# A change to a kernel

A Trainium2 kernel in raw Bass. Each change is traced through the code before it is run; then its result is given, and at the end why.

## The inputs

From the reference program:

~~~python
kernel_name = 'mk_prb_d2_jaxref_r8_5a176e'
~~~

The reference program's inputs, by name, type and shape:

~~~text
L0_attn_x: float32 [8, 256, 128]
L0_attn_norm_g: float32 [128]
L0_attn_norm_b: float32 [128]
L0_attn_f_Win: float32 [512, 128]
L0_attn_f_convw: float32 [256, 1, 4]
L0_attn_f_convb: float32 [256]
L0_attn_f_Wx: float32 [40, 256]
L0_attn_f_Wdt: float32 [256, 8]
L0_attn_f_bdt: float32 [256]
L0_attn_f_Alog: float32 [256, 16]
L0_attn_f_D: float32 [256]
L0_attn_f_Wout: float32 [128, 256]
L0_attn_b_Win: float32 [512, 128]
L0_attn_b_convw: float32 [256, 1, 4]
L0_attn_b_convb: float32 [256]
L0_attn_b_Wx: float32 [40, 256]
L0_attn_b_Wdt: float32 [256, 8]
L0_attn_b_bdt: float32 [256]
L0_attn_b_Alog: float32 [256, 16]
L0_attn_b_D: float32 [256]
L0_attn_b_Wout: float32 [128, 256]
L0_ffn_W1: float32 [8, 128, 512]
L0_ffn_b1: float32 [8, 512]
L0_ffn_W2: float32 [8, 512, 128]
L0_ffn_b2: float32 [8, 128]
L0_ffn_Wr: float32 [128, 8]
L0_ffn_br: float32 [8]
L0_ffn_gamma: float32 [128]
L0_ffn_beta: float32 [128]
L1_attn_norm1_w: float32 [128]
L1_attn_norm2_w: float32 [128]
L1_attn_g_wq: float32 [128, 128]
L1_attn_g_kv_down: float32 [128, 32]
L1_attn_g_k_up: float32 [32, 32]
L1_attn_g_v_up: float32 [32, 32]
L1_attn_g_wo: float32 [128, 128]
L1_attn_l_wq: float32 [128, 128]
L1_attn_l_wk: float32 [128, 32]
L1_attn_l_wv: float32 [128, 32]
L1_attn_l_wo: float32 [128, 128]
L1_ffn_Wg: float32 [128, 8]
L1_ffn_W1: float32 [8, 128, 512]
L1_ffn_W2: float32 [8, 512, 128]
~~~

## The kernel

This version passes the check below. Parts that the changes do not touch are left out, as marked.

~~~python
from contextlib import ExitStack
import concourse.bass as bass
from concourse import mybir
from concourse.bass import ds
F32 = mybir.dt.float32
BF16 = mybir.dt.bfloat16
F16 = mybir.dt.float16
U32 = mybir.dt.uint32
ALU = mybir.AluOpType
ACT = mybir.ActivationFunctionType
AX = mybir.AxisListType
P = 128
D = 128
SEQS, SEQ = 8, 256
TOK = SEQS * SEQ
TILES = TOK // P
INNER = 256
HALVES = INNER // P
STATES = 16
RANK = 8
TAPS = 4
LN_EPS = 1e-5
RMS_EPS = 1e-6
EXPERTS = 8
HIDDEN = 512
CHUNKS = HIDDEN // P
HEADS, KV, HD = 16, 4, 8
GROUP = HEADS // KV
LAT = 32
WINDOW = 32
VW = 32
CAP = SEQ // EXPERTS
COLS = 512
PAIRS = TOK // COLS
STEPS = 2 * PAIRS
ALL = STEPS * STATES
UNITS = 2 * HALVES
GATE_STATE = 4
DEEP = 3
C_BANKS = 2
PAIRS0 = 2 * SEQS
GROUPS = 2 * SEQS // 2
GT = TILES // 4
QH, KH = GT * HEADS, GT * KV
RING = 4
NPAR = TAPS + 3 + STATES
XROWS = 3 * 2 * STATES + RANK
DT_ROW = 3 * 2 * STATES
PACK = HIDDEN + CHUNKS + HIDDEN
PACK1 = 2 * HIDDEN
R_BASE = 1
MASKED = -30000.0
SIGNALS = [
# ... lines 54 to 73 left out
def timeline():
    def events(words):
        names = [word.rstrip("0123456789") for word in words.split()]
        return [(name, *(int(c) for c in word[len(name):])) for name, word in zip(names, words.split())]
    order = events("A00 S00 A01 S01 B00 A02 S02 B01 C00 A03 S03 B02 C01 T00 B03 C02 T01 C03 T02 T03 "
                   "gate0 gate1 gate2 bias up0")
    readers = list(order)
    tensor = {5: "T10", 6: "u00 T11", 7: "u01 T12", 8: "z00 T13", 9: "z01", 11: "x0", 13: "dt00", 15: "dt01"}
    others = {0: "A10 A11", 1: "A12 A13", 2: "S10 S11", 3: "S12 S13 B10 B11", 4: "C10 C11 B12 B13", 5: "T10 C12 C13",
              6: "u00 T11", 7: "u01 T12", 8: "z00 T13", 9: "z01", 11: "x0", 12: "mid0", 13: "dt00", 15: "dt01 setup"}
    for p in range(PAIRS0):
        if p + 1 < PAIRS0:
            order.append(("up", p + 1))
        order += events(tensor.get(p, "")) + [("down", p)]
        readers += [("down", p)] + events(others.get(p, ""))
    start = len(order)
    for g in range(STEPS):
        slots = {}
        if g:
            slots[8] = ("finish", g - 1)
        if g + 1 < STEPS:
            slots.update({0: ("u", g + 1, 0), 3: ("u", g + 1, 1), 5: ("z", g + 1, 0), 6: ("z", g + 1, 1), 10: ("x", g + 1),
                          11: ("mid", g + 1), 12: ("dt", g + 1, 0), 13: ("dt", g + 1, 1)})
        for j in range(STATES):
            order.append(("spread", g * STATES + j))
            if j in slots:
                order.append(slots[j])
            order.append(("state", g * STATES + j))
    order.append(("end",))
    order.append(("finish", STEPS - 1))
    rest = [ev for ev in order[start:] if ev[0] != "spread"]
    k = 0
    while k + 1 < len(rest):
        if rest[k][0] != "state" and rest[k + 1][0] == "state":
            rest[k], rest[k + 1] = rest[k + 1], rest[k]
            k += 1
        k += 1
    return order, readers + rest
ORDER, READERS = timeline()
STAGE = {kind: {ev: n for n, ev in enumerate(ev for ev in (ORDER if kind == "T" else READERS) if ev[0] == kind)}
         for kind in "ASBCT"}
SIDE = {ev: n for n, ev in enumerate(ev for ev in ORDER if ev[0] in ("gate", "u", "z", "x", "dt", "finish"))}
def attention_timeline():
    slots = {}
    def put(at, *ev):
        slots.setdefault(at, []).append(ev)
# ... lines 120 to 136 left out
        first = [ev for ev in here if ev[0] == "turn"]
# ... lines 138 to 140 left out
BLOCKS = ((0, 0), (1, 1), (0, 1))
UNITS1 = 2 * SEQS * len(BLOCKS) * KV // 2
AT_ORDER, AT_READERS = attention_timeline()
FILL = AT_READERS[:AT_READERS.index(("unit", 0))]
assert set(FILL) == set(AT_ORDER[:len(FILL)])
AT_ORDER, AT_READERS = AT_ORDER[len(FILL):], AT_READERS[len(FILL):]
FILL_AT = {e: FILL[2 * (e - 1):2 * e if e < EXPERTS - 1 else None] for e in range(1, EXPERTS)}
TURN = {ev: n for n, ev in enumerate(ev for ev in FILL + AT_ORDER if ev[0] in ("turn", "back"))}
PREP = {ev: n for n, ev in enumerate(ev for ev in FILL + AT_ORDER if ev[0] in ("T", "L", "Q", "K", "O1", "O2"))}
def build(nc, a, out):
    with ExitStack() as ctx:
        def sb(name, shape, dt=F32):
            return ctx.enter_context(nc.sbuf_tensor(name, shape, dt))
        sem = {name: ctx.enter_context(nc.semaphore(name)) for name in SIGNALS}
        ps = ctx.enter_context(nc.psum_tensor("ps", [P, 8, 512], F32))
# ... lines 156 to 165 left out
        ident = sb("ident", [P, P])
        cols = sb("cols", [P, 4])
        par = sb("par", [P, 2, HALVES, NPAR])
        diagD = sb("diagD", [P, 2, HALVES, P])
# ... lines 170 to 173 left out
        def sb(name, shape, dt=F32):
            return l0.enter_context(nc.sbuf_tensor(name, shape, dt))
# ... lines 176 to 180 left out
        u_s = sb("u_s", [P, 2, HALVES, COLS])
        z_s = sb("z_s", [P, 2, HALVES, COLS])
        dt = sb("dt", [P, 2, HALVES, COLS])
        dtu = sb("dtu", [P, 2, HALVES, COLS])
        dt_a = sb("dt_a", [P, COLS])
        dt_b = sb("dt_b", [P, COLS])
        dtr = sb("dtr", [P, COLS])
        bc = sb("bc", [96, 2, COLS], BF16)
        bc_rest = sb("bc_rest", [96, COLS])
        bc_mid = sb("bc_mid", [96, COLS], BF16)
        b_sb = sb("b_sb", [P, DEEP, COLS])
        w_r = sb("w_r", [P, EXPERTS])
        br = sb("br", [SEQS, EXPERTS])
        b2 = sb("b2", [EXPERTS, D])
        gb = sb("gb", [P, 2, D])
        small = sb("small", [SEQS, 16, EXPERTS])
        iota8 = sb("iota8", [SEQS, EXPERTS])
# ... lines 198 to 202 left out
        cw = sb("cw", [P, 2 * SEQS])
        seqstat = sb("seqstat", [P, 2, 4, 2])
        e0 = ExitStack()
        wbuf = e0.enter_context(nc.sbuf_tensor("wbuf", [P, RING, PACK], F32))
        hT = e0.enter_context(nc.sbuf_tensor("hT", [P, 2, CHUNKS, SEQ], F32))
        e0.close()
        drive = sb("drive", [P, DEEP * HALVES, COLS])
        decay = sb("decay", [P, DEEP * HALVES, COLS])
        h = sb("h", [P, UNITS, COLS])
        hc = sb("hc", [P, DEEP * HALVES, COLS])
        yg = sb("yg", [P, HALVES, COLS])
        l0.close()
        def sb(name, shape, dt=F32):
            return ctx.enter_context(nc.sbuf_tensor(name, shape, dt))
        rope = sb("rope", [P, 2, 2, 2 * D])
        rope_k = sb("rope_k", [P, 2, 2, GT * KV * HD])
# ... lines 219 to 246 left out
        xe = sb("xe", [P, SEQS, EXPERTS, CAP])
        eo = slot[:].rearrange("p t e c -> p (t e c)")[:, 0:SEQS * 2 * D].rearrange("p (b s d) -> p b s d", b=SEQS, s=2)
        probs = sb("probs", [P, 3, KV, COLS])
        wbuf1 = sb("wbuf1", [P, RING, PACK1])
        hT1 = probs[:].rearrange("p n g c -> p (n g c)")[:, 0:2 * CHUNKS * SEQ].rearrange("p (r c n) -> p r c n", r=2, c=CHUNKS)
        heads = moe
        B_BANK, C_BANK, Y_BANK, SIDE_BANK = 0, 1, 3, 7
        PREP_BANK, TURN_BANK, AV_BANK = 6, 7, 4
        BACK_BANK = TURN_BANK
        side = ps[:, SIDE_BANK, :]
        block = ctx.enter_context(nc.Block())
        def after(eng, name, count):
            if not (isinstance(count, int) and count <= 0):
                eng.wait_ge(sem[name], count)
        def seqs(t):
            return t.rearrange("p (b t) -> p b t", t=SEQ)
        def both(ring, slot):
            return ring[:, HALVES * slot:HALVES * slot + HALVES]
        def over_halves(t):
            return t.unsqueeze(1).broadcast_to([P, HALVES, COLS])
        @block.sync
        def _(sp):
            for k in range(4):
                rows = slice(4 * k, 4 * k + 4)
                sp.dma_start(x_sb[:, rows], a["x"].rearrange("(t p) d -> p t d", p=P)[:, rows]) \
                    .then_inc(sem[f"x_loaded{k}"], 16)
            sp.dma_start(ident[:], a["ident"]).then_inc(sem["consts_loaded"], 16)
            sp.dma_start(cols[:], a["cols"]).then_inc(sem["consts_loaded"], 16)
            sp.dma_start(par[:], a["par"]).then_inc(sem["consts_loaded"], 16)
# ... lines 276 to 286 left out
            for p in range(PAIRS0):
                after(sp, "e0_down", p - RING + 1)
                e = sp.value_load(index[p // 2:p // 2 + 1, p % 2:p % 2 + 1], min_val=0, max_val=EXPERTS - 1)
                sp.dma_start(wbuf[:, p % RING], a["pack0"][ds(e, 1)].rearrange("e p n -> p (e n)")) \
                    .then_inc(sem[f"expert_loaded{p % RING}"], 16)
            sp.wait_ge(sem["side_free"], SIDE["dt", STEPS - 1, 1] + 1)
            for dst, name in ((rope, "rope"), (rope_k, "rope_k"), (masks, "masks"), (ident16, "ident16"), (w_q, "w_q"), (w_kvd, "w_kvd"),
                              (w_kvu, "w_kvu"), (w_kv, "w_kv"), (w_o, "w_o"), (w_g, "w_g"), (tri, "tri")):
# ... lines 295 to 306 left out
        def _(pool):
            pool.memset(halfc[:], -0.5).then_inc(sem["halfconst"], 1)
            pool.memset(ones8[:], 1.0).then_inc(sem["halfconst"], 1)
            pool.wait_ge(sem["halfconst"], 2)
            def rstd(use):
                after(pool, "var_done", use + 1)
                pool.tensor_tensor(stat[:, 3], stat[:, 2], halfc[:], ALU.pow).then_inc(sem["pow_done"], 1)
            def drive_state(N):
                after(pool, "b_copied", N + 1)
                after(pool, "scan_done", N - DEEP + 1)
                pool.tensor_tensor(both(drive, N % DEEP), dtu[:, N // STATES % 2], over_halves(b_sb[:, N % DEEP]), ALU.mult) \
                    .then_inc(sem["drive_ready"], 1)
            for ev in READERS:
                if ev[0] == "B":
                    rows = slice(4 * ev[2], 4 * ev[2] + 4)
                    pool.wait_ge(sem["ln_var"], STAGE["B"][ev] + 1)
                    pool.tensor_tensor(stat[:, 3, rows], stat[:, 2, rows], halfc[:, rows], ALU.pow).then_inc(sem["ln_pow"], 1)
                elif ev[0] == "state":
                    N = ev[1]
                    if N == 0:
                        pool.wait_ge(sem["dtu_ready"], HALVES)
                        drive_state(0)
                        drive_state(1)
                    if N + 2 < ALL:
                        if (N + 2) % STATES == 0:
                            pool.wait_ge(sem["dtu_ready"], HALVES * ((N + 2) // STATES + 1))
                        drive_state(N + 2)
                elif ev[0] == "dt":
                    _, g, half = ev
                    n = HALVES * g + half
                    pool.wait_ge(sem["dt_ready"], n + 1)
                    pool.wait_ge(sem["u_ready"], g + 1)
                    after(pool, "drive_ready", STATES * (g - 1))
                    pool.tensor_tensor(dtu[:, g % 2, half], dt[:, g % 2, half], u_s[:, g % 2, half], ALU.mult) \
                        .then_inc(sem["dtu_ready"], 1)
                elif ev[0] == "down" and ev[1] % 2:
                    b = ev[1] // 2
                    pool.wait_ge(sem["ln0_var"], b + 1)
                    pool.tensor_tensor(seqstat[:, b % 2, 3], seqstat[:, b % 2, 2], halfc[:, 0:2], ALU.pow) \
                        .then_inc(sem["ln0_pow"], 1)
            rstd(0)
            pool.wait_ge(sem["normed"], 1)
            pool.memset(v_ring[:], 0.0).then_inc(sem["ones_ready"], 1)
            pool.wait_ge(sem["ones_ready"], 1)
            pool.memset(v_ring[:, :, :, :, HD:HD + 1], 1.0).then_inc(sem["ones_ready"], 1)
            for ev in FILL + AT_READERS:
                if ev[0] == "rms":
                    rows = slice(GT * (ev[1] % 4), GT * (ev[1] % 4 + 1))
                    pool.wait_ge(sem["rms_var"], ev[1] + 1)
                    pool.tensor_tensor(stat[:, 3, rows], stat[:, 2, rows], halfc[:, rows], ALU.pow).then_inc(sem["rms_pow"], 1)
        @block.scalar
        def _(act):
            act.preload_act_table_set("natural_log_exp_and_others")
            def norm_part(ev):
# ... lines 361 to 365 left out
                elif kind == "T":
                    act.wait_ge(sem["ln_turned"], STAGE["T"][ev] + 1)
                    if use == 0:
                        act.activation(xnT[:, toks], ps[:, k], ACT.Copy).then_inc(sem["ln_copied"], 1)
                    else:
                        act.activation(xmT[:, toks], ps[:, 6], ACT.Identity,
                                       scale=cols[:, 0:1], bias=cols[:, 1:2]).then_inc(sem["ln_copied"], 1)
            def gelu(p):
                after(act, "e0_down", p - 1)
                for c in range(CHUNKS):
                    act.wait_ge(sem["e0_up"], 2 * p + c // 2 + 1)
                    act.activation(hT[:, p % 2, c], ps[:, 2 * (p % 2) + c // 2, (c % 2) * SEQ:(c % 2 + 1) * SEQ], ACT.Gelu,
                                   bias=wbuf[:, p % RING, HIDDEN + c:HIDDEN + c + 1]).then_inc(sem["e0_gelu"], 1)
            def side_part(ev):
# ... lines 380 to 386 left out
                elif kind == "z" and half == 0:
                    after(act, "gated", g - 1)
                    act.activation(z_s[:, g % 2, 0], side, ACT.Copy).then_inc(sem["side_free"], 1)
                elif kind == "z":
                    act.activation(z_s[:, g % 2, 1], side, ACT.Silu).then_inc(sem["side_free"], 1)
                    act.wait_ge(sem["side_free"], SIDE["z", g, 0] + 1)
                    act.activation(z_s[:, g % 2, 0], z_s[:, g % 2, 0], ACT.Silu).then_inc(sem["z_ready"], 1)
                    act.wait_ge(sem["side_free"], SIDE["u", g, 1] + 1)
                    act.activation(u_s[:, g % 2], conv[:], ACT.Silu).then_inc(sem["u_ready"], 1)
                    if g:
                        act.preload_act_table_set("natural_log_exp_and_others")
                elif kind == "x":
                    act.activation(dtr[DT_ROW:DT_ROW + RANK], ps[DT_ROW:DT_ROW + RANK, SIDE_BANK], ACT.Copy) \
                        .then_inc(sem["dtr_ready"], 1)
                    after(act, "c_spread", STATES * (g - 1))
                    act.activation(bc[:, g % 2], ps[0:96, SIDE_BANK], ACT.Copy).then_inc(sem["hi_ready"], 1)
                else:
                    n = HALVES * g + half
# ... lines 405 to 413 left out
                    act.activation(dt_a[:], dt_a[:], ACT.Ln, bias=1.0).then_inc(sem["dt_ln"], 1)
            def mid(g):
                act.wait_ge(sem["side_free"], SIDE["x", g] + 1)
                after(act, "bc_ready", g)
                act.activation(bc_mid[:], bc_rest[:], ACT.Copy).then_inc(sem["mid_ready"], 1)
            def copy_b(N):
                after(act, "b_spread", N + 1)
                after(act, "drive_ready", N - DEEP + 1)
                act.activation(b_sb[:, N % DEEP], ps[:, B_BANK], ACT.Copy).then_inc(sem["b_copied"], 1)
            def state(N):
                g, j = N // STATES, N % STATES
                lo = 0 if g >= PAIRS else 1
                if j == 0:
                    act.wait_ge(sem["dt_ready"], HALVES * (g + 1))
                    act.wait_ge(sem["a_ready"], 1)
                if N == 0:
                    act.wait_ge(sem["ln0_added"], SEQS)
                    copy_b(0)
                    copy_b(1)
                for half in range(HALVES):
                    turned = N - PAIRS * STATES
                    if N == 0:
                        act.wait_ge(sem["zero_cols"], 1)
                    elif 0 <= turned < DEEP:
                        act.wait_ge(sem["zero_cols"], 2 + turned)
                    after(act, "scan_done", N - DEEP + 1)
                    act.activation(seqs(decay[:, 2 * (N % DEEP) + half])[:, :, lo:lo + SEQ - 1],
                                   seqs(dt[:, g % 2, half])[:, :, lo:lo + SEQ - 1],
                                   ACT.Exp, scale=negA[:, g // PAIRS, half, j:j + 1]).then_inc(sem["decay_ready"], 1)
                    if half == 0 and N + 2 < ALL:
                        copy_b(N + 2)
            def gate():
                act.wait_ge(sem["gate_step"], 2)
                act.activation(small[:, 2], small[:, 1], ACT.Exp).then_inc(sem["gate_act"], 1)
                act.wait_ge(sem["gate_step"], 6)
                act.activation(small[:, 9, 0:1], small[:, 8, 0:1], ACT.Exp).then_inc(sem["gate_act"], 1)
            for ev in READERS:
# ... lines 451 to 469 left out
            for k in range(4):
                act.wait_ge(sem["turned"], k + 1)
                act.activation(xnT[:, k * 512:(k + 1) * 512], ps[:, k], ACT.Copy).then_inc(sem["turned_copied"], 1)
            act.wait_ge(sem["r_dve"], R_BASE + 2)
            act.activation(route[:, 1], route[:, 0], ACT.Exp).then_inc(sem["r_act"], 1)
# ... lines 475 to 478 left out
            def prepare(ev):
# ... lines 480 to 493 left out
                elif kind == "L":
                    act.wait_ge(sem["prep_ready"], PREP[ev] + 1)
                    act.activation(latT[:, cols_k], ps[0:LAT, PREP_BANK], ACT.Copy).then_inc(sem["prep_free"], 1)
                elif kind == "K":
                    act.wait_ge(sem["prep_ready"], PREP[ev] + 1)
                    act.wait_ge(sem["ones_ready"], 2)
                    after(act, "av_done", 2 * len(BLOCKS) * (G - 1))
                    act.activation(v_ring[:, r, :, :, 0:HD],
                                   ps[:, PREP_BANK, 0:GT * 2 * KV * HD].rearrange("p (t c) -> p t c", t=GT)[:, :, KV * HD:]
                                   .rearrange("p t (g d) -> p t g d", d=HD), ACT.Copy).then_inc(sem["v_ready"], 1)
                elif kind == "sqr":
                    act.wait_ge(sem["roped"], G + 1)
# ... lines 506 to 521 left out
                elif kind == "O1":
                    act.wait_ge(sem["prep_ready"], PREP[ev] + 1)
                    act.activation(xmT[:, cols_k], ps[:, PREP_BANK], ACT.Copy).then_inc(sem["prep_free"], 1)
            for e in range(EXPERTS):
                for c in range(CHUNKS):
# ... lines 527 to 540 left out
            def exps(U):
                t = U // 2
                heads_u = slice(2 * (U % 2), 2 * (U % 2) + 2)
                act.wait_ge(sem["scores_ready"], U + 1)
                after(act, "av_done", t - 2)
                if t >= 3 * SEQS and BLOCKS[t % 3] == (0, 1):
                    keys, width = slice(P - WINDOW, P), GROUP * WINDOW
                else:
                    keys, width = slice(0, P), COLS
                act.activation(probs[keys, t % 3, heads_u, 0:width], ps[keys, heads_u, 0:width], ACT.Exp,
                               scale=HD ** -0.5).then_inc(sem["probs_ready"], 1)
            def copy_av(n):
                act.wait_ge(sem["av_done"], 3 * (n // 2) + (3 if n % 2 else 1))
                if n >= 2:
                    act.wait_ge(sem["turn_q"], TURN["back", n - 2] + 1)
                act.activation(avT[:, n % 2], ps[:, AV_BANK + n % 2], ACT.Copy).then_inc(sem["av_copied"], 1)
            for ev in AT_READERS:
                if ev[0] == "unit":
# ... lines 559 to 564 left out
        def _(dve):
            def setup():
                dve.wait_ge(sem["consts_loaded"], 48)
                dve.tensor_tensor(spreadf[:], ident[0:96, 0:32], ident[0:96, 32:64], ALU.add).then_inc(sem["spread_ready"], 1)
                dve.wait_ge(sem["spread_ready"], 1)
                dve.tensor_tensor(spread_w[:], spreadf[:], ident[0:96, 64:96], ALU.add).then_inc(sem["spread_ready"], 1)
                for dr in range(2):
                    for half in range(HALVES):
                        dve.tensor_scalar(diagD[:, dr, half], ident[:], par[:, dr, half, TAPS + 2:TAPS + 3], None,
                                          ALU.mult).then_inc(sem["diag_ready"], 1)
                dve.wait_ge(sem["a_exp"], 1)
                dve.tensor_scalar(negA[:], negA[:], -1.0, None, ALU.mult).then_inc(sem["a_ready"], 1)
            def bcast(t):
                return t.unsqueeze(2).broadcast_to([P, TILES, D])
# ... lines 579 to 598 left out
                def over(t):
                    return t.unsqueeze(2).broadcast_to([P, 4, D])
# ... lines 601 to 625 left out
            def side_part(ev):
# ... lines 627 to 653 left out
                elif kind == "dt":
                    dve.wait_ge(sem["dt_ln"], HALVES * g + half + 1)
                    after(dve, "decay_ready", STATES * HALVES * (g - 1))
                    dve.tensor_tensor(dt[:, g % 2, half], dt_a[:], dt_b[:], ALU.add).then_inc(sem["dt_ready"], 1)
            def scan(N):
                dve.wait_ge(sem["decay_ready"], HALVES * (N + 1))
                dve.wait_ge(sem["drive_ready"], N + 1)
                after(dve, "hc_ready", N - 1)
                turn = slice(None, None, -1) if N // STATES >= PAIRS else slice(None)
                def line(ring, slot):
                    return both(ring, slot).rearrange("p k c -> p (k c)")[:, turn]
                dve.tensor_tensor_scan(line(h, N % 2), line(decay, N % DEEP), line(drive, N % DEEP), 0.0,
                                       ALU.mult, ALU.add).then_inc(sem["scan_done"], 1)
            def times_c(N):
                dve.wait_ge(sem["scan_done"], N + 1)
                dve.wait_ge(sem["c_spread"], N + 1)
                after(dve, "y_added", HALVES * (N - DEEP + 1))
                dve.tensor_tensor(both(hc, N % DEEP), both(h, N % 2), over_halves(ps[:, C_BANK + N % C_BANKS]), ALU.mult) \
                    .then_inc(sem["hc_ready"], 1)
            def zero_boundary(slots, col):
                dve.memset(decay[:, slots].rearrange("p k (b t) -> p k b t", t=SEQ)[:, :, :, col:col + 1], 0.0) \
                    .then_inc(sem["zero_cols"], 1)
            def state(N):
                if N == 0:
                    zero_boundary(slice(0, DEEP * HALVES), 0)
                    dve.wait_ge(sem["zero_cols"], 1)
                scan(N)
                if N:
                    times_c(N - 1)
                if N > STATES and N % STATES == GATE_STATE:
                    gate_y(N // STATES - 1)
                if PAIRS * STATES - DEEP <= N < PAIRS * STATES:
                    dve.wait_ge(sem["scan_done"], N + 1)
                    zero_boundary(slice(HALVES * (N % DEEP), HALVES * (N % DEEP) + HALVES), SEQ - 1)
            def gate_y(g):
                dve.wait_ge(sem["y_added"], STATES * HALVES * (g + 1))
                if g:
                    dve.wait_ge(sem["side_ready"], SIDE["finish", g - 1] + 1)
                dve.tensor_tensor(yg[:], ps[:, Y_BANK + HALVES * (g % 2):Y_BANK + HALVES * (g % 2) + HALVES], z_s[:, g % 2],
                                  ALU.mult).then_inc(sem["gated"], 1)
            def finish(ev):
                g = ev[1]
                rows = slice(4 * (g % PAIRS), 4 * (g % PAIRS) + 4)
                dve.wait_ge(sem["side_ready"], SIDE[ev] + 1)
                if g >= PAIRS:
                    dve.wait_ge(sem["side_free"], SIDE["finish", g - PAIRS] + 1)
                else:
                    dve.wait_ge(sem["ln0_added"], SEQS)
                dve.tensor_tensor((x_sb if g >= PAIRS else acc)[:, rows], acc[:, rows],
                                  side.rearrange("p (t d) -> p t d", d=D), ALU.add).then_inc(sem["side_free"], 1)
            def gate():
                step = [0]
                def link(ins):
                    step[0] += 1
                    ins.then_inc(sem["gate_step"], 1)
                    dve.wait_ge(sem["gate_step"], step[0])
                s = small
                dve.wait_ge(sem["gate_weights_loaded"], 96)
                dve.wait_ge(sem["side_ready"], SIDE["gate", 0] + 1)
                dve.scalar_tensor_tensor(out=s[:, 0], in0=side[0:SEQS, 0:EXPERTS], scalar=1.0 / SEQ, in1=br[:],
                                         op0=ALU.mult, op1=ALU.add).then_inc(sem["side_free"], 1)
                dve.wait_ge(sem["side_free"], SIDE["gate", 0] + 1)
                link(dve.tensor_reduce(s[:, 3, 0:1], s[:, 0], AX.X, ALU.max))
                link(dve.tensor_scalar(s[:, 1], s[:, 0], s[:, 3, 0:1], None, ALU.subtract))
                dve.wait_ge(sem["gate_act"], 1)
                link(dve.tensor_reduce(s[:, 3, 1:2], s[:, 2], AX.X, ALU.add))
                link(dve.reciprocal(s[:, 3, 2:3], s[:, 3, 1:2]))
                link(dve.tensor_scalar(s[:, 4], s[:, 2], s[:, 3, 2:3], None, ALU.mult))
                dve.max(s[:, 5], s[:, 4]).then_inc(sem["cw_ready"], 1)
                dve.wait_ge(sem["cw_ready"], 1)
                link(dve.tensor_tensor(s[:, 8, 0:1], s[:, 5, 1:2], s[:, 5, 0:1], ALU.subtract))
                dve.max_index(index[:], s[:, 5], s[:, 4]).then_inc(sem["index_ready"], 1)
                dve.wait_ge(sem["index_ready"], 1)
                link(dve.tensor_copy(s[:, 6], index[:]))
                dve.wait_ge(sem["gate_act"], 2)
                link(dve.tensor_scalar(s[:, 10, 0:1], s[:, 9, 0:1], 1.0, None, ALU.add))
                link(dve.reciprocal(s[:, 11, 0:1], s[:, 10, 0:1]))
                link(dve.tensor_tensor(s[:, 11, 1:2], s[:, 11, 0:1], s[:, 9, 0:1], ALU.mult))
                for k in range(2):
                    link(dve.tensor_scalar(s[:, 12 + k], iota8[:], s[:, 6, k:k + 1], s[:, 11, k:k + 1],
                                           ALU.is_equal, ALU.mult))
                link(dve.tensor_tensor(s[:, 14], s[:, 12], s[:, 13], ALU.add))
                link(dve.tensor_tensor(wdiag[:], ident[0:SEQS, 0:SEQS].unsqueeze(2).broadcast_to([SEQS, SEQS, 2]),
                                       s[:, 11, 0:2].unsqueeze(1).broadcast_to([SEQS, SEQS, 2]), ALU.mult))
                assert step[0] == 14
            def gate_copy(k):
                dve.wait_ge(sem["side_ready"], SIDE["gate", k] + 1)
                if k == 1:
                    dve.tensor_copy(cwT[:], side[0:EXPERTS, 0:SEQS]).then_inc(sem["side_free"], 1)
                else:
                    dve.tensor_copy(cw[:], side[:, 0:2 * SEQS]).then_inc(sem["side_free"], 1)
# ... lines 745 to 771 left out
                def over(t):
                    return t.unsqueeze(2).broadcast_to([P, 2, D])
                def link(k, ins):
                    ins.then_inc(sem["ln0_step"], 1)
                    dve.wait_ge(sem["ln0_step"], 8 * b + k)
# ... lines 777 to 788 left out
            for ev in READERS:
# ... lines 790 to 808 left out
                elif ev[0] == "setup":
                    setup()
            dve.wait_ge(sem["side_free"], SIDE["finish", STEPS - 1] + 1)
            layernorm(0, x_sb[:], xn[:])
            step = [R_BASE]
            def link(ins):
                step[0] += 1
                ins.then_inc(sem["r_dve"], 1)
                dve.wait_ge(sem["r_dve"], step[0])
            def per_expert(t):
                return t.unsqueeze(2).broadcast_to([P, TILES, EXPERTS])
# ... lines 820 to 910 left out
            def copy_turned(b, part):
                dve.wait_ge(sem["turn_q"], TURN["turn", b, part] + 1)
                if part == 0:
                    after(dve, "scores_ready", 6 * (b - 1))
                    ins = dve.tensor_copy(kT[:, b % 2], ps[:, TURN_BANK, 0:SEQ])
                else:
                    ins = dve.tensor_copy(qT[:, b % 2, :, (part - 1) * P:part * P],
                                          ps[:, TURN_BANK].rearrange("p (j n) -> p j n", n=P))
                ins.then_inc(sem["turn_copied"], 1)
            def fill(e):
                for ev in FILL_AT.get(e, ()):
                    if ev[0] == "turn":
                        copy_turned(ev[1], ev[2])
                    else:
                        prepare(ev)
# ... lines 926 to 937 left out
            def head_out(n):
                o = ps[:, BACK_BANK].rearrange("p (j g d) -> p g j d", j=GROUP, g=KV)
                dve.wait_ge(sem["turn_q"], TURN["back", n] + 1)
                if n >= 2:
                    dve.wait_ge(sem["turn_copied"], TURN["back", n - 2] + 1)
                dve.reciprocal(den[:, n % 2].rearrange("p (g j) -> p g j", g=KV), o[:, :, :, HD]) \
                    .then_inc(sem["den_done"], 1)
                dve.wait_ge(sem["den_done"], n + 1)
                dve.tensor_tensor(heads[:, n % TILES].rearrange("p (g j d) -> p g j d", g=KV, j=GROUP),
                                  o[:, :, :, 0:HD],
                                  den[:, n % 2].rearrange("p (g j) -> p g j", g=KV).unsqueeze(3)
                                  .broadcast_to([P, KV, GROUP, HD]), ALU.mult).then_inc(sem["turn_copied"], 1)
# ... lines 950 to 957 left out
        def _(pe):
            def side_free(ev):
                after(pe, "side_free", SIDE[ev])
            pe.wait_ge(sem["consts_loaded"], 48)
            def norm_part(ev):
                _, use, k = ev
                pe.wait_ge(sem["ln_done"], STAGE["C"]["C", use, k] + 1)
                if use and k:
                    pe.wait_ge(sem["ln_copied"], STAGE["T"]["T", 1, k - 1] + 1)
                bank = 6 if use else k
                for t in range(4):
                    last = pe.transpose(ps[:, bank, t * P:(t + 1) * P], (xm if use else xn)[:, 4 * k + t], ident[:])
                last.then_inc(sem["ln_turned"], 1)
            def project(ev):
                kind, g, half = (*ev, 0)[:3]
                dr = g // PAIRS
                toks = slice((g % PAIRS) * COLS, (g % PAIRS + 1) * COLS)
                side_free(ev)
                if kind in "uz":
                    c = (kind == "z") * INNER + half * P
                    pe.wait_ge(sem["mamba_weights_loaded"], 64)
                    pe.wait_ge(sem["ln_copied"], STAGE["T"]["T", 1, g % PAIRS] + 1)
                    last = pe.matmul(side, w_in[:, dr, c:c + P], xmT[:, toks], start=True, stop=True)
                elif kind == "x":
                    pe.wait_ge(sem["u_ready"], g + 1)
                    for h2 in range(HALVES):
                        last = pe.matmul(ps[0:XROWS, SIDE_BANK], w_x[:, dr, h2], u_s[:, g % 2, h2],
                                         start=(h2 == 0), stop=(h2 == HALVES - 1))
                else:
                    pe.wait_ge(sem["dtr_ready"], g + 1)
                    last = pe.matmul(side, w_dt[DT_ROW:DT_ROW + RANK, dr, half * P:(half + 1) * P],
                                     dtr[DT_ROW:DT_ROW + RANK], start=True, stop=True)
                last.then_inc(sem["side_ready"], 1)
            def add_y(N):
                g = N // STATES
                if N % STATES == 0:
                    after(pe, "gated", g - 1)
                    for half in range(HALVES):
                        pe.matmul(ps[:, Y_BANK + 2 * (g % 2) + half], diagD[:, g // PAIRS, half], u_s[:, g % 2, half],
                                  start=True, stop=True, skip_group_check=True)
                pe.wait_ge(sem["hc_ready"], N + 1)
                for half in range(HALVES):
                    pe.matmul(ps[:, Y_BANK + 2 * (g % 2) + half], ident[:], hc[:, 2 * (N % DEEP) + half], start=False, stop=True,
                              skip_group_check=True).then_inc(sem["y_added"], 1)
            def spread_b(N):
                g, j = N // STATES, N % STATES
                if j == 0:
                    pe.wait_ge(sem["bc_ready"], g + 1)
                after(pe, "b_copied", N)
                pe.matmul(ps[:, B_BANK], spread_w[:, j:j + 1].broadcast_to([96, P]), bc[:, g % 2],
                          start=True, stop=True).then_inc(sem["b_spread"], 1)
            def spread(N):
                g, j = N // STATES, N % STATES
                if N == 0:
                    pe.wait_ge(sem["spread_ready"], 2)
                    pe.wait_ge(sem["diag_ready"], 4)
                    pe.wait_ge(sem["e0_added"], PAIRS0)
                    spread_b(0)
                    spread_b(1)
                if N + 2 < ALL:
                    spread_b(N + 2)
                after(pe, "hc_ready", N - C_BANKS + 1)
                pe.matmul(ps[:, C_BANK + N % C_BANKS], spread_w[:, STATES + j:STATES + j + 1].broadcast_to([96, P]),
                          bc[:, g % 2], start=True, stop=True).then_inc(sem["c_spread"], 1)
            def finish(ev):
                g = ev[1]
                side_free(ev)
                pe.wait_ge(sem["gated"], g + 1)
                for t in range(4):
                    for half in range(HALVES):
                        last = pe.matmul(side[:, t * D:(t + 1) * D], yg[:, half, t * P:(t + 1) * P],
                                         w_out[:, g // PAIRS, half], start=(half == 0), stop=(half == HALVES - 1))
                last.then_inc(sem["side_ready"], 1)
            def gate(ev):
                side_free(ev)
                if ev[1] == 0:
                    pe.wait_ge(sem["pool_mean"], 4)
                    pe.wait_ge(sem["gate_weights_loaded"], 96)
                    last = pe.matmul(side[0:SEQS, 0:EXPERTS], pooled[:], w_r[:], start=True, stop=True)
                elif ev[1] == 1:
                    pe.wait_ge(sem["gate_step"], 14)
                    last = pe.transpose(side[0:EXPERTS, 0:SEQS], small[:, 14], ident[0:SEQS, 0:SEQS])
                else:
                    pe.wait_ge(sem["halfconst"], 2)
                    last = pe.matmul(side[:, 0:2 * SEQS], ones8[:], wdiag[:].rearrange("p b k -> p (b k)"),
                                     start=True, stop=True)
                last.then_inc(sem["side_ready"], 1)
            def up(p):
                r, k = p % RING, p % 2
                x = xnT[:, p // 2 * SEQ:(p // 2 + 1) * SEQ]
                pe.wait_ge(sem[f"expert_loaded{r}"], 16 * (p // RING + 1))
                after(pe, "e0_gelu", CHUNKS * (p - 1))
                for c in range(CHUNKS):
                    last = pe.matmul(ps[:, 2 * k + c // 2, (c % 2) * SEQ:(c % 2 + 1) * SEQ],
                                     wbuf[:, r, c * P:(c + 1) * P], x, start=True, stop=True)
                    if c % 2:
                        last.then_inc(sem["e0_up"], 1)
# ... lines 1055 to 1068 left out
            def bias():
                pe.wait_ge(sem["side_free"], SIDE["gate", 2] + 1)
                for b in range(SEQS):
                    last = pe.matmul(ps[:, 4 + b // 4, (b % 4) * D:(b % 4 + 1) * D], cwT[:, b:b + 1].broadcast_to([EXPERTS, P]),
                                     b2[:], start=True, stop=True)
                last.then_inc(sem["bias_ready"], 1)
            for ev in ORDER:
                if ev[0] == "spread":
                    spread(ev[1])
                elif ev[0] == "state":
                    if ev[1] >= DEEP:
                        add_y(ev[1] - DEEP)
                elif ev[0] in ("u", "z", "x", "dt"):
                    project(ev)
                elif ev[0] == "finish":
                    finish(ev)
                elif ev[0] == "end":
                    for N in range(ALL - DEEP, ALL):
                        add_y(N)
                elif ev[0] == "T":
                    norm_part(ev)
# ... lines 1090 to 1111 left out
            pe.matmul(ps[:, 5, 64:128], tri[:, 1], mask16[:, 0::2], start=True, stop=False)
            pe.matmul(ps[:, 5, 64:128], tri[:, 0], mask16[:, 1::2], start=False, stop=True).then_inc(sem["r_pe"], 1)
            pe.wait_ge(sem["r_dve"], R_BASE + 13)
            for k in range(4):
# ... lines 1116 to 1127 left out
            def prepare(ev):
# ... lines 1129 to 1134 left out
                elif kind == "O1":
                    pe.wait_ge(sem["turn_copied"], TURN["back", GT * (G + 1) - 1] + 1)
                if kind == "L":
                    last = pe.matmul(ps[0:LAT, PREP_BANK], w_kvd[:], xmT[:, k * GT * P:(k + 1) * GT * P], start=True, stop=True)
# ... lines 1139 to 1168 left out
            def up(e):
                pe.wait_ge(sem[f"expert_loaded{e % RING}"], 16 * (PAIRS0 // RING + e // RING + 1))
                after(pe, "e_gelu", CHUNKS * (e - 1))
                for c in range(CHUNKS):
                    last = pe.matmul(ps[:, 2 * (e % 2) + c // 2, (c % 2) * SEQ:(c % 2 + 1) * SEQ],
                                     wbuf1[:, e % RING, c * P:(c + 1) * P], xe[:, :, e],
                                     start=True, stop=True)
                    if c % 2:
                        last.then_inc(sem["e_up"], 1)
            def down(e):
                pe.wait_ge(sem["e_gelu"], CHUNKS * (e + 1))
                after(pe, "e_out", e - 1)
                for c in range(CHUNKS):
                    last = pe.matmul(ps[:, 4 + e % 2, 0:SEQ], wbuf1[:, e % RING, HIDDEN + c * D:HIDDEN + (c + 1) * D],
                                     hT1[:, e % 2, c], start=(c == 0), stop=(c == CHUNKS - 1))
                last.then_inc(sem["e_down"], 1)
# ... lines 1185 to 1253 left out
            def turn_back(n):
                pe.wait_ge(sem["av_copied"], n + 1)
                after(pe, "turn_copied", TURN["back", n])
                for j in range(GROUP):
                    last = pe.transpose(ps[:, BACK_BANK, j * P:(j + 1) * P], avT[:, n % 2, j * P:(j + 1) * P], ident[:])
                last.then_inc(sem["turn_q"], 1)
# ... lines 1260 to 1272 left out
    def mamba(p):
        w = {k: np.asarray(v[f"L0_attn_{p}_{k}"]) for k in ("Win", "convw", "convb", "Wx", "Wdt", "bdt", "Alog", "D", "Wout")}
        per = np.concatenate([w["convw"][:, 0], w["convb"][:, None], w["bdt"][:, None], w["D"][:, None], w["Alog"]], 1)
        bc = w["Wx"][RANK:].T
        return {
            "par": per.reshape(HALVES, P, NPAR).transpose(1, 0, 2),
            "w_in": w["Win"].T,
            "w_x": np.concatenate([bc, bc, bc, w["Wx"][:RANK].T], 1).reshape(HALVES, P, XROWS).transpose(1, 0, 2),
            "w_dt": w["Wdt"].T,
            "w_out": w["Wout"].T.reshape(HALVES, P, D).transpose(1, 0, 2),
        }
# ... lines 1284 to 1306 left out
def constants():
# ... lines 1308 to 1312 left out
    for base in (1000000.0, 10000.0):
# ... lines 1314 to 1317 left out
        ropes.append([np.tile(t, (1, HEADS)).reshape(2, P, D).transpose(1, 0, 2).reshape(P, 2 * D) for t in (cos, sin)])
# ... lines 1319 to 1330 left out
def kernel(**inputs):
# ... lines 1332 to 1337 left out
    for name, a in layouts(inputs).items():
        a = _np.ascontiguousarray(a)
        arrays[f"in_{name}"] = a
        args[name] = nc.dram_tensor(f"in_{name}", a.shape, _mybir.dt.from_np(a.dtype), kind="ExternalInput").ap()
    out = nc.dram_tensor("out", (TOK, D), F32, kind="ExternalOutput").ap()
# ... lines 1343 to 1346 left out
~~~

## The check

Each version is built for the chip and then run in the instruction-level simulator with its race detector on. The run must end, and the outputs must be finite and agree with the reference within bounds. A version can fail by a data race, a semaphore race, a deadlock, NaN or inf, wrong values, a read of memory that it has not written, or a refusal by the build. The simulator fills memory that was never written with NaN and refuses most reads of bytes that still belong to an earlier tile.

## Change 1, to the kernel above

~~~diff
--- before.py
+++ after.py
@@ -35,9 +35,14 @@
 STEPS = 2 * PAIRS
 ALL = STEPS * STATES
 UNITS = 2 * HALVES
-GATE_STATE = 4
+GATE_STATE = 3
 DEEP = 3
-C_BANKS = 2
+ADDED = {3: (), 4: (), 5: (5,), 6: (5, 4), 7: (4, 3)}
+PRODUCTS = 5
+DRIVES = 3
+B_RING = 3
+AHEAD = 2
+C_BANKS = 4
 PAIRS0 = 2 * SEQS
 GROUPS = 2 * SEQS // 2
 GT = TILES // 4
@@ -90,10 +95,10 @@
     for g in range(STEPS):
         slots = {}
         if g:
-            slots[8] = ("finish", g - 1)
+            slots[5] = ("finish", g - 1)
         if g + 1 < STEPS:
-            slots.update({0: ("u", g + 1, 0), 3: ("u", g + 1, 1), 5: ("z", g + 1, 0), 6: ("z", g + 1, 1), 10: ("x", g + 1),
-                          11: ("mid", g + 1), 12: ("dt", g + 1, 0), 13: ("dt", g + 1, 1)})
+            slots.update({0: ("u", g + 1, 0), 2: ("u", g + 1, 1), 6: ("z", g + 1, 0), 7: ("z", g + 1, 1), 9: ("x", g + 1),
+                          10: ("mid", g + 1), 11: ("dt", g + 1, 0), 13: ("dt", g + 1, 1)})
         for j in range(STATES):
             order.append(("spread", g * STATES + j))
             if j in slots:
@@ -188,7 +193,7 @@
         bc = sb("bc", [96, 2, COLS], BF16)
         bc_rest = sb("bc_rest", [96, COLS])
         bc_mid = sb("bc_mid", [96, COLS], BF16)
-        b_sb = sb("b_sb", [P, DEEP, COLS])
+        b_sb = sb("b_sb", [P, B_RING, COLS])
         w_r = sb("w_r", [P, EXPERTS])
         br = sb("br", [SEQS, EXPERTS])
         b2 = sb("b2", [EXPERTS, D])
@@ -206,10 +211,10 @@
         wbuf = e0.enter_context(nc.sbuf_tensor("wbuf", [P, RING, PACK], F32))
         hT = e0.enter_context(nc.sbuf_tensor("hT", [P, 2, CHUNKS, SEQ], F32))
         e0.close()
-        drive = sb("drive", [P, DEEP * HALVES, COLS])
+        drive = sb("drive", [P, DRIVES * HALVES, COLS])
         decay = sb("decay", [P, DEEP * HALVES, COLS])
         h = sb("h", [P, UNITS, COLS])
-        hc = sb("hc", [P, DEEP * HALVES, COLS])
+        hc = sb("hc", [P, PRODUCTS * HALVES, COLS])
         yg = sb("yg", [P, HALVES, COLS])
         l0.close()
         def sb(name, shape, dt=F32):
@@ -250,7 +255,7 @@
         wbuf1 = sb("wbuf1", [P, RING, PACK1])
         hT1 = probs[:].rearrange("p n g c -> p (n g c)")[:, 0:2 * CHUNKS * SEQ].rearrange("p (r c n) -> p r c n", r=2, c=CHUNKS)
         heads = moe
-        B_BANK, C_BANK, Y_BANK, SIDE_BANK = 0, 1, 3, 7
+        B_BANK, C_BANK, Y_BANK, SIDE_BANK = 0, 1, 5, 7
         PREP_BANK, TURN_BANK, AV_BANK = 6, 7, 4
         BACK_BANK = TURN_BANK
         side = ps[:, SIDE_BANK, :]
@@ -313,8 +318,8 @@
                 pool.tensor_tensor(stat[:, 3], stat[:, 2], halfc[:], ALU.pow).then_inc(sem["pow_done"], 1)
             def drive_state(N):
                 after(pool, "b_copied", N + 1)
-                after(pool, "scan_done", N - DEEP + 1)
-                pool.tensor_tensor(both(drive, N % DEEP), dtu[:, N // STATES % 2], over_halves(b_sb[:, N % DEEP]), ALU.mult) \
+                after(pool, "scan_done", N - DRIVES + 1)
+                pool.tensor_tensor(both(drive, N % DRIVES), dtu[:, N // STATES % 2], over_halves(b_sb[:, N % B_RING]), ALU.mult) \
                     .then_inc(sem["drive_ready"], 1)
             for ev in READERS:
                 if ev[0] == "B":
@@ -325,12 +330,13 @@
                     N = ev[1]
                     if N == 0:
                         pool.wait_ge(sem["dtu_ready"], HALVES)
-                        drive_state(0)
-                        drive_state(1)
-                    if N + 2 < ALL:
-                        if (N + 2) % STATES == 0:
-                            pool.wait_ge(sem["dtu_ready"], HALVES * ((N + 2) // STATES + 1))
-                        drive_state(N + 2)
+                        for first in range(DRIVES - 1):
+                            drive_state(first)
+                    M = N + DRIVES - 1
+                    if M < ALL:
+                        if M % STATES == 0:
+                            pool.wait_ge(sem["dtu_ready"], HALVES * (M // STATES + 1))
+                        drive_state(M)
                 elif ev[0] == "dt":
                     _, g, half = ev
                     n = HALVES * g + half
@@ -418,8 +424,8 @@
                 act.activation(bc_mid[:], bc_rest[:], ACT.Copy).then_inc(sem["mid_ready"], 1)
             def copy_b(N):
                 after(act, "b_spread", N + 1)
-                after(act, "drive_ready", N - DEEP + 1)
-                act.activation(b_sb[:, N % DEEP], ps[:, B_BANK], ACT.Copy).then_inc(sem["b_copied"], 1)
+                after(act, "drive_ready", N - B_RING + 1)
+                act.activation(b_sb[:, N % B_RING], ps[:, B_BANK], ACT.Copy).then_inc(sem["b_copied"], 1)
             def state(N):
                 g, j = N // STATES, N % STATES
                 lo = 0 if g >= PAIRS else 1
@@ -428,8 +434,8 @@
                     act.wait_ge(sem["a_ready"], 1)
                 if N == 0:
                     act.wait_ge(sem["ln0_added"], SEQS)
-                    copy_b(0)
-                    copy_b(1)
+                    for first in range(AHEAD):
+                        copy_b(first)
                 for half in range(HALVES):
                     turned = N - PAIRS * STATES
                     if N == 0:
@@ -440,8 +446,8 @@
                     act.activation(seqs(decay[:, 2 * (N % DEEP) + half])[:, :, lo:lo + SEQ - 1],
                                    seqs(dt[:, g % 2, half])[:, :, lo:lo + SEQ - 1],
                                    ACT.Exp, scale=negA[:, g // PAIRS, half, j:j + 1]).then_inc(sem["decay_ready"], 1)
-                    if half == 0 and N + 2 < ALL:
-                        copy_b(N + 2)
+                    if half == 0 and N + AHEAD < ALL:
+                        copy_b(N + AHEAD)
             def gate():
                 act.wait_ge(sem["gate_step"], 2)
                 act.activation(small[:, 2], small[:, 1], ACT.Exp).then_inc(sem["gate_act"], 1)
@@ -662,13 +668,13 @@
                 turn = slice(None, None, -1) if N // STATES >= PAIRS else slice(None)
                 def line(ring, slot):
                     return both(ring, slot).rearrange("p k c -> p (k c)")[:, turn]
-                dve.tensor_tensor_scan(line(h, N % 2), line(decay, N % DEEP), line(drive, N % DEEP), 0.0,
+                dve.tensor_tensor_scan(line(h, N % 2), line(decay, N % DEEP), line(drive, N % DRIVES), 0.0,
                                        ALU.mult, ALU.add).then_inc(sem["scan_done"], 1)
             def times_c(N):
                 dve.wait_ge(sem["scan_done"], N + 1)
                 dve.wait_ge(sem["c_spread"], N + 1)
-                after(dve, "y_added", HALVES * (N - DEEP + 1))
-                dve.tensor_tensor(both(hc, N % DEEP), both(h, N % 2), over_halves(ps[:, C_BANK + N % C_BANKS]), ALU.mult) \
+                after(dve, "y_added", HALVES * (N - PRODUCTS + 1))
+                dve.tensor_tensor(both(hc, N % PRODUCTS), both(h, N % 2), over_halves(ps[:, C_BANK + N % C_BANKS]), ALU.mult) \
                     .then_inc(sem["hc_ready"], 1)
             def zero_boundary(slots, col):
                 dve.memset(decay[:, slots].rearrange("p k (b t) -> p k b t", t=SEQ)[:, :, :, col:col + 1], 0.0) \
@@ -689,7 +695,7 @@
                 dve.wait_ge(sem["y_added"], STATES * HALVES * (g + 1))
                 if g:
                     dve.wait_ge(sem["side_ready"], SIDE["finish", g - 1] + 1)
-                dve.tensor_tensor(yg[:], ps[:, Y_BANK + HALVES * (g % 2):Y_BANK + HALVES * (g % 2) + HALVES], z_s[:, g % 2],
+                dve.tensor_tensor(yg[:], ps[:, Y_BANK:Y_BANK + HALVES], z_s[:, g % 2],
                                   ALU.mult).then_inc(sem["gated"], 1)
             def finish(ev):
                 g = ev[1]
@@ -991,13 +997,13 @@
             def add_y(N):
                 g = N // STATES
                 if N % STATES == 0:
-                    after(pe, "gated", g - 1)
+                    after(pe, "gated", g)
                     for half in range(HALVES):
-                        pe.matmul(ps[:, Y_BANK + 2 * (g % 2) + half], diagD[:, g // PAIRS, half], u_s[:, g % 2, half],
+                        pe.matmul(ps[:, Y_BANK + half], diagD[:, g // PAIRS, half], u_s[:, g % 2, half],
                                   start=True, stop=True, skip_group_check=True)
                 pe.wait_ge(sem["hc_ready"], N + 1)
                 for half in range(HALVES):
-                    pe.matmul(ps[:, Y_BANK + 2 * (g % 2) + half], ident[:], hc[:, 2 * (N % DEEP) + half], start=False, stop=True,
+                    pe.matmul(ps[:, Y_BANK + half], ident[:], hc[:, HALVES * (N % PRODUCTS) + half], start=False, stop=True,
                               skip_group_check=True).then_inc(sem["y_added"], 1)
             def spread_b(N):
                 g, j = N // STATES, N % STATES
@@ -1012,10 +1018,10 @@
                     pe.wait_ge(sem["spread_ready"], 2)
                     pe.wait_ge(sem["diag_ready"], 4)
                     pe.wait_ge(sem["e0_added"], PAIRS0)
-                    spread_b(0)
-                    spread_b(1)
-                if N + 2 < ALL:
-                    spread_b(N + 2)
+                    for first in range(AHEAD):
+                        spread_b(first)
+                if N + AHEAD < ALL:
+                    spread_b(N + AHEAD)
                 after(pe, "hc_ready", N - C_BANKS + 1)
                 pe.matmul(ps[:, C_BANK + N % C_BANKS], spread_w[:, STATES + j:STATES + j + 1].broadcast_to([96, P]),
                           bc[:, g % 2], start=True, stop=True).then_inc(sem["c_spread"], 1)
@@ -1076,8 +1082,9 @@
                 if ev[0] == "spread":
                     spread(ev[1])
                 elif ev[0] == "state":
-                    if ev[1] >= DEEP:
-                        add_y(ev[1] - DEEP)
+                    for back in ADDED.get(ev[1] % STATES if ev[1] >= STATES else -1, (DEEP,)):
+                        if ev[1] >= back:
+                            add_y(ev[1] - back)
                 elif ev[0] in ("u", "z", "x", "dt"):
                     project(ev)
                 elif ev[0] == "finish":
~~~

### Trace

1. The hunks in order.
   - Constants: `GATE_STATE` 4→3, new `ADDED`, `PRODUCTS=5`, `DRIVES=3`, `B_RING=3`, `AHEAD=2`, `C_BANKS` 2→4.
   - Timeline: finish moves 8→5, u1 3→2, z 5,6→6,7, x 10→9, mid 11→10, dt 12,13→11,12.
   - SBUF: `b_sb` and `drive` keep their size. `hc` goes from 6 to 10 halves of 2 KiB, so +8 KiB per partition.
   - PSUM: `Y_BANK` 3→5.
   - Pool, ACT and scan: rings are renamed, with the same numbers.
   - `times_c`: the `y_added` wait follows `PRODUCTS`.
   - `gate_y` and `add_y`: one Y pair replaces two, and the wait becomes `gated >= g`.
   - `spread`: renamed lookahead.
   - PE loop: `add_y` is driven by `ADDED`.

2. Banks. B is 0, C is 1 to 4, Y is 5 and 6, side is 7: disjoint, and all inside 8 banks. Each Y half fills one bank, so its `start=True` clears only its own bits, as the Trainium skill's PSUM page states for a bank × quadrant.

3. Is each `add_y` issued once, in order? For N<16 the key is -1, so the default (3,) applies: state 3 adds 0 and state 15 adds 12. States 16, 17, 18 add 13, 14, 15. States 19 and 20 add nothing, 21 adds 16, 22 adds 17 and 18, 23 adds 19 and 20, 24 adds 21. The last step runs the same way: state 127 adds 124, and "end" adds 125 to 127. The sequence is complete and monotone.

4. Y reuse. `gate_y(g-1)` runs on the vector queue in state 16g+3 and waits `y_added >= 32g`. The last of those increments comes from `add_y(16g-1)` at PE state 16g+2, so it is issued without needing the gate. `add_y(16g)` starts with `after(pe, "gated", g)`, at PE state 16g+5. For g=1 that is gated ≥1, which `gate_y(0)` supplies. The overwrite of banks 5 and 6 is closed by that wait.

5. C ring. `spread(N)` waits `hc_ready >= N-3`, so `times_c(N-4)` has finished with bank 1+N%4. At N=4 it waits 1; at N=127, 124. The reader waits `c_spread >= N+1`. Closed.

6. hc ring of five. `times_c(N)` waits `y_added >= 2(N-4)`, hence `add_y(N-5)` has read slot N%5. PE indexes `HALVES * (N % PRODUCTS)`, and `both` uses the same slots. N=5 waits 2. Correct.

7. Can the delayed additions stall the vector queue? Around g=1:
   - Vector state 20 runs `times_c(19)`, needing 30 from `add_y(14)`. State 21 runs `times_c(20)`, needing 32, met at PE state 18.
   - State 22 needs 34, from `add_y(16)` at PE state 21. Before that, PE meets `finish(0)`, which needs gated 1 (vector state 19) and side freed by u1 (after vector state 18).
   - State 23 needs 36, from PE state 22. PE's z0 slot there waits for the vector `finish(0)`, which the reader order places after vector state 21, not 22. No cycle.
   - State 25 runs `times_c(24)`, needing 40, given by PE state 23 (total 42). PE's z1 slot there waits for ACT's z0, which follows ACT state 22. That state needs `b_spread` 25, issued by `spread(22)` ahead of the slot.

8. Does PE reach state 18 before the gate? Slot 2 is u1, which waits for side freed by u0 on the vector side after state 16. `spread(18)` waits `hc_ready` 15. Vector state 19 runs `times_c(18)`, needing `c_spread` 19 and `y_added` 28, given by `add_y(13)` at PE state 16. Only then does `gate_y(0)` wait for 32. It proceeds.

9. Buffers behind the moved slots. z(g+1) on ACT waits gated g, so `z_s` of g-1 is consumed; that arrives at state 3, before slot 6. `u_s` is written after this wait on the same queue. The gate implies `y_added` 32g, hence the diagonal matmuls of g-1, and through the scans the `dtu` reads. The diagonal matmul of step g reads the other half of `u_s`, and that half is next written only after gated g+1. Closed.

10. `bc` is rewritten after `c_spread >= 16g` in step g, already met at slot 9. dt writes wait `decay_ready` 32g and dtu writes wait `drive_ready` 16g. `bc_ready` is needed by `spread_b` of the next step at state 14, and mid sits at 10. `dtu_ready` is needed by the pool at state 14, and dt half 1 is at 12. Parts of `side_part` are left out, but the spacing x, mid, dt, dt is unchanged.

11. `yg`: `gate_y(g)` waits `side_ready` past `finish(g-1)`, now at slot 5 of step g. PE's finish waits `gated >= g+1` in its own index. Write and read are ordered both ways. On `side_free`, each side matmul waits for every earlier count, so the new order finish, z0, z1 gives unambiguous values through the recomputed `SIDE`.

12. Who last held banks 4, 5 and 6? Banks 4 and 5 hold bias and, by the left-out lines, possibly expert outputs; `spread(0)` waits `e0_added >= PAIRS0`. Bank 6 was read by ACT at T13. PE first writes it at state 3, after `spread_b(5)` waited `b_copied >= 5`. That increment comes from an ACT instruction far behind T13 on a queue the Trainium skill calls strict FIFO. Later, banks 0 to 3 are written by layer 1 only after the last finish and layernorm. Closed as far as the lines show.

13. Space. Visible and inferable l0 tensors, with those that stay for the whole kernel, come to less than the roughly 208 KiB usable, so 8 KiB likely fits; the full total cannot be formed. `yg` moves up 8 KiB, and layer 1 tensors overlay l0. The rope and weight loads start after the last dt and sit at l0's low offsets, which do not move. Where `wbuf1` lies and when it is first loaded (lines 295 to 306) is left out. This remains the open risk.

14. Operands. The matmuls, scans and multiplies keep their engines. `times_c` has one PSUM input and one SBUF input, and so does `gate_y`. Legal.

15. Weighing: no fault follows from the printed lines. The riskiest new access is the diagonal matmul overwriting the single Y pair, closed by `after(pe, "gated", g)` with `ADDED` delaying it past the gate. The forecast is a pass, with the hidden overlay of layer 1 loads on the shifted `hc`/`yg` as remaining doubt.

Verdict before the run: it passes the check (chance of passing: 80 in 100).

### Result

The version passed the check.

## Why change 1 passed

A near version deadlocked:

~~~text
DeadlockException: Deadlock detected!
simulate(): machine quiescent with 22 timeline(s) still parked — deadlock:
  Core 0: PL waits for an instruction of its own.
  Core 0: PL is stuck at I-434 (EventSemaphore, just before kernel.py:320): dtu_ready (Sem152) is 3 and must be >= 4. PL I-438 (TensorTensor, kernel.py:344) would add 1, but comes 3 instructions after this wait, on the same engine; 12 more instructions would add to it.
  Core 0: ACT is stuck at I-1235 (Activation, kernel.py:426): drive_ready (Sem157) is 16 and must be >= 17. PL I-435 (TensorTen
~~~

From that version to this one (the hunks that bear on the fault; 6 others are left out):

~~~diff
--- before.py
+++ after.py
@@ -36,10 +36,12 @@
 ALL = STEPS * STATES
 UNITS = 2 * HALVES
-GATE_STATE = 4
+GATE_STATE = 3
 DEEP = 3
-DRIVES = 4
-B_RING = 4
-AHEAD = 3
-C_BANKS = 2
+ADDED = {3: (), 4: (), 5: (5,), 6: (5, 4), 7: (4, 3)}
+PRODUCTS = 5
+DRIVES = 3
+B_RING = 3
+AHEAD = 2
+C_BANKS = 4
 PAIRS0 = 2 * SEQS
 GROUPS = 2 * SEQS // 2
@@ -94,7 +96,7 @@
         slots = {}
         if g:
-            slots[7] = ("finish", g - 1)
+            slots[5] = ("finish", g - 1)
         if g + 1 < STEPS:
-            slots.update({0: ("u", g + 1, 0), 2: ("u", g + 1, 1), 5: ("z", g + 1, 0), 6: ("z", g + 1, 1), 9: ("x", g + 1),
+            slots.update({0: ("u", g + 1, 0), 2: ("u", g + 1, 1), 6: ("z", g + 1, 0), 7: ("z", g + 1, 1), 9: ("x", g + 1),
                           10: ("mid", g + 1), 11: ("dt", g + 1, 0), 13: ("dt", g + 1, 1)})
         for j in range(STATES):
~~~

The tightest place is the Pool queue at the step boundary. `timeline()` swaps each slot event behind the state of its slot, so `13: ("dt", g + 1, 1)` is met after state 16g+13 and before 16g+14. `M = N + DRIVES - 1` decides where Pool waits `dtu_ready` for the next step. With `DRIVES = 3`, M = 16 falls at N = 14, one event after Pool issued the multiply that brings `dtu_ready` to 4.

The near version has the same dt slot but `DRIVES = 4`, so M = 16 falls at N = 13. Pool waits for `dtu_ready` 4 while its own fourth increment stands later in the same queue. The message says this: I-434 sees 3, needs 4, and I-438 comes 3 instructions after on the same engine. ACT's wait for `drive_ready` 17 at 16 follows from that: `copy_b(20)` with `B_RING = 4` needs 17, and drives 0 to 15 give 16.

The rule is from the code and the message: a queue cannot pass a wait whose missing increment it issues later. The other new risk, a single Y pair, is held by `after(pe, "gated", g)`, with `ADDED` putting `add_y(16g)` at PE state 16g+5, while `gate_y(g-1)` needs only `add_y(16g-1)`, at 16g+2. No near run tests that part.

On a chip. No chip run of this version is shown, and a pass in the simulator leaves that open.

The trace in hindsight. The forecast was right. Step 10 held the deciding place, Pool's need at state 14, but with a wrong slot. Step 1, "dt 12,13→11,12", is false: the new slots are 11 and 13. Step 10, "dt half 1 is at 12", is false: it is at 13, handled after state 13, so nothing stands between it and the wait. Step 10, "the spacing x, mid, dt, dt is unchanged", is false: 10, 11, 12, 13 became 9, 10, 11, 13. The y counts in steps 3, 4, 7 and 8 recount correctly. Steps 7 to 10 rested partly on the left-out `side_part`, step 12 on left-out bank users and step 13 on a guessed space total. The pass settles the space and overlay doubts for the build and simulator only.

To carry over. When a change moves producer slots or a lookahead depth in a hand-ordered kernel, compute for each queue the trip at which the lookahead wait first needs the next step, and check that the same queue's own producing event stands before it after any reordering.
